# Adjacency mask built through a narrow DRAM copy and DMA transposes, with paired-row node order, in place of TensorE transposes

A Trainium2 kernel in Tile, reviewed for correctness before it was run.

## The reference

~~~python
import numpy as np
import jax
import jax.numpy as jnp
def _softmax(x, axis=-1):
    return jax.nn.softmax(x, axis=axis)
def _gelu(x):
    return jax.nn.gelu(x, approximate=True)
def _silu(x):
    return jax.nn.silu(x)
def _sigmoid(x):
    return jax.nn.sigmoid(x)
def _layernorm(x, axis=-1, eps=1e-5):
    m = jnp.mean(x, axis=axis, keepdims=True)
    v = jnp.var(x, axis=axis, keepdims=True)
    return (x - m) / jnp.sqrt(v + eps)
def _scatter_add(tgt, idx, src, axis=0):
    return tgt.at[idx].add(src)
def _segment_sum(src, seg, n):
    return jax.ops.segment_sum(src, seg, n)
kernel_name = 'mk_adj_preln_d4_adj_256_c664c3'
def setup_inputs(seed: int = 0):
    np.random.seed(seed)
    _w = jnp.asarray
    def _rec_inputs():
        import jax
        import jax.numpy as jnp
        _gk = jax.random.key(seed)
        x = -0.0002928 + 1 * jax.random.normal(jax.random.fold_in(_gk, 1), (16, 1024, 256), jnp.float32)
        _a = jax.random.bernoulli(jax.random.fold_in(_gk, 2), 0.00390625, (16, 1024, 1024))
        _a = jnp.logical_or(_a, jnp.swapaxes(_a, -1, -2))
        _a = jnp.logical_or(_a, jnp.eye(1024, dtype=bool))
        adj = _a.astype(jnp.int32)
        return x, adj
    x, adj = _rec_inputs()
    def _L0_gnn_setup():
        import jax, jax.numpy as jnp
        import numpy as np
        NEG_INF = -1000000000.0
        SLOPE = 0.2
        key = jax.random.key(seed)
        k1, k2, k3, k4 = jax.random.split(key, 4)
        B, N, Fin, Fout = (16, 1024, 256, 256)
        h = jax.random.normal(k1, (B, N, Fin), dtype=jnp.float32)
        adj = jax.random.randint(k2, (B, N, N), 0, 2, dtype=jnp.int32)
        W = jax.random.normal(k3, (Fin, Fout), dtype=jnp.float32) * (1.0 / np.sqrt(Fin))
        a = jax.random.normal(k4, (2 * Fout,), dtype=jnp.float32) * (1.0 / np.sqrt(2 * Fout))
        return {'h': h, 'adj': adj, 'W': W, 'a': a}
    _L0_gnn_all = _L0_gnn_setup()
    _L0_gnn_in = {k: v for k, v in _L0_gnn_all.items() if k in ('W', 'a', )}
    del _L0_gnn_all
    def _L1_gnn_setup():
        import jax, jax.numpy as jnp
        import numpy as np
        ALPHA = 0.2
        key = jax.random.key(seed)
        k1, k2, k3, k4 = jax.random.split(key, 4)
        B, N, F_IN, F_OUT = (4, 4096, 256, 256)
        h = jax.random.normal(k1, (B, N, F_IN), dtype=jnp.float32)
        adj = jax.random.randint(k2, (B, N, N), 0, 2, dtype=jnp.int32)
        std_W = 1.414 * np.sqrt(2.0 / (F_IN + F_OUT))
        W = jax.random.normal(k3, (F_IN, F_OUT), dtype=jnp.float32) * std_W
        std_a = 1.414 * np.sqrt(2.0 / (1 + 2 * F_OUT))
        a = jax.random.normal(k4, (1, 2 * F_OUT), dtype=jnp.float32) * std_a
        return {'h': h, 'adj': adj, 'W': W, 'a': a}
    _L1_gnn_all = _L1_gnn_setup()
    _L1_gnn_in = {k: v for k, v in _L1_gnn_all.items() if k in ('W', 'a', )}
    del _L1_gnn_all
    def _L2_gnn_setup():
        import jax, jax.numpy as jnp
        import numpy as np
        B, N, F = (4, 2048, 256)
        NEG = -9000000000000000.0
        key = jax.random.key(seed)
        k1, k2, k3, k4 = jax.random.split(key, 4)
        x = jax.random.normal(k1, (B, N, F), dtype=jnp.float32)
        adj = jax.random.randint(k2, (B, N, N), 0, 2, dtype=jnp.int32)
        W = jax.random.normal(k3, (F, F), dtype=jnp.float32) * 0.07
        a = jax.random.normal(k4, (2 * F, 1), dtype=jnp.float32) * 0.07
        return {'x': x, 'adj': adj, 'W': W, 'a': a}
    _L2_gnn_all = _L2_gnn_setup()
    _L2_gnn_in = {k: v for k, v in _L2_gnn_all.items() if k in ('W', 'a', )}
    del _L2_gnn_all
    def _L3_gnn_setup():
        import jax, jax.numpy as jnp
        import numpy as np
        B, N, D = (8, 1024, 256)
        H, HO = (4, 64)
        T = 5
        NEG = -1000000000.0
        EPS = 1e-06
        key = jax.random.key(seed)
        ks = jax.random.split(key, 6)
        nodes_embed = jax.random.normal(ks[0], (B, N, D), dtype=jnp.float32)
        node_adj = jax.random.randint(ks[1], (B, N, N), 0, T + 1)
        W = jax.random.normal(ks[2], (H, D, HO), dtype=jnp.float32) * (1.0 / np.sqrt(D))
        a_src = jax.random.normal(ks[3], (H, T, HO), dtype=jnp.float32) * 0.1
        a_dst = jax.random.normal(ks[4], (H, T, HO), dtype=jnp.float32) * 0.1
        bias = jnp.zeros((H, HO), dtype=jnp.float32)
        ln_gamma = jnp.ones((H, HO), dtype=jnp.float32)
        ln_beta = jnp.zeros((H, HO), dtype=jnp.float32)
        return {'nodes_embed': nodes_embed, 'node_adj': node_adj, 'W': W, 'a_src': a_src, 'a_dst': a_dst, 'bias': bias, 'ln_gamma': ln_gamma, 'ln_beta': ln_beta}
    _L3_gnn_all = _L3_gnn_setup()
    _L3_gnn_in = {k: v for k, v in _L3_gnn_all.items() if k in ('W', 'a_src', 'a_dst', 'bias', 'ln_gamma', 'ln_beta', )}
    del _L3_gnn_all
    return {
        "x": x,
        "adj": adj,
        "L0_gnn_W": _L0_gnn_in["W"],
        "L0_gnn_a": _L0_gnn_in["a"],
        "L1_gnn_W": _L1_gnn_in["W"],
        "L1_gnn_a": _L1_gnn_in["a"],
        "L2_gnn_W": _L2_gnn_in["W"],
        "L2_gnn_a": _L2_gnn_in["a"],
        "L3_gnn_W": _L3_gnn_in["W"],
        "L3_gnn_a_src": _L3_gnn_in["a_src"],
        "L3_gnn_a_dst": _L3_gnn_in["a_dst"],
        "L3_gnn_bias": _L3_gnn_in["bias"],
        "L3_gnn_ln_gamma": _L3_gnn_in["ln_gamma"],
        "L3_gnn_ln_beta": _L3_gnn_in["ln_beta"],
    }
def reference(x, adj, L0_gnn_W, L0_gnn_a, L1_gnn_W, L1_gnn_a, L2_gnn_W, L2_gnn_a, L3_gnn_W, L3_gnn_a_src, L3_gnn_a_dst, L3_gnn_bias, L3_gnn_ln_gamma, L3_gnn_ln_beta):
    import jax
    import jax.numpy as jnp
    def _L0_gnn_ref(h, adj, W, a):
        import jax, jax.numpy as jnp
        import numpy as np
        NEG_INF = -1000000000.0
        SLOPE = 0.2
        Fout = W.shape[1]
        Wh = jnp.einsum('bnf,fo->bno', h, W)
        a1, a2 = (a[:Fout], a[Fout:])
        f1 = Wh @ a1
        f2 = Wh @ a2
        e = jax.nn.leaky_relu(f1[:, :, None] + f2[:, None, :], negative_slope=SLOPE)
        e = jnp.where(adj == 0, NEG_INF, e)
        attention = jax.nn.softmax(e, axis=-1)
        h_prime = jnp.einsum('bij,bjo->bio', attention, Wh)
        return h_prime
    def _L1_gnn_ref(h, adj, W, a):
        import jax, jax.numpy as jnp
        import numpy as np
        ALPHA = 0.2
        F_out = W.shape[1]
        Hh = jnp.einsum('bni,io->bno', h, W)
        a_src = a[0, :F_out]
        a_dst = a[0, F_out:]
        s = jnp.einsum('bno,o->bn', Hh, a_src)
        d = jnp.einsum('bno,o->bn', Hh, a_dst)
        logits = s[:, :, None] + d[:, None, :]
        e = jnp.where(adj != 0, jnp.exp(-jax.nn.leaky_relu(logits, negative_slope=ALPHA)), jnp.zeros((), dtype=Hh.dtype))
        rowsum = jnp.sum(e, axis=-1, keepdims=True)
        rowsum = jnp.where(rowsum == 0.0, 1.0, rowsum)
        h_prime = jnp.einsum('bnm,bmo->bno', e, Hh) / rowsum
        return jax.nn.elu(h_prime)
    def _L2_gnn_ref(x, adj, W, a):
        import jax, jax.numpy as jnp
        import numpy as np
        B, N, F = (4, 2048, 256)
        NEG = -9000000000000000.0
        h = jnp.einsum('bnf,fg->bng', x, W)
        f_src = h @ a[:F, 0]
        f_dst = h @ a[F:, 0]
        e = jax.nn.relu(f_src[:, :, None] + f_dst[:, None, :])
        att = jnp.where(adj > 0, e, NEG)
        att = jax.nn.softmax(att, axis=2)
        h_prime = jnp.einsum('bnm,bmf->bnf', att, h)
        return jax.nn.elu(h_prime)
    def _L3_gnn_ref(nodes_embed, node_adj, W, a_src, a_dst, bias, ln_gamma, ln_beta):
        import jax, jax.numpy as jnp
        import numpy as np
        B, N, D = (8, 1024, 256)
        H, HO = (4, 64)
        T = 5
        NEG = -1000000000.0
        EPS = 1e-06
        h = jnp.einsum('bnd,hde->bhne', nodes_embed, W)
        e_src = jnp.einsum('bhne,hte->bhtn', h, a_src)
        e_dst = jnp.einsum('bhne,hte->bhtn', h, a_dst)
        n_types = a_src.shape[1]
        weight = jnp.zeros(h.shape[:2] + (h.shape[2], h.shape[2]), dtype=h.dtype)
        for t in range(n_types):
            mask = (node_adj == t + 1).astype(h.dtype)[:, None]
            weight = weight + mask * (e_src[:, :, t, :, None] + e_dst[:, :, t, None, :])
        weight = jax.nn.leaky_relu(weight, negative_slope=0.01)
        weight = jnp.where(node_adj[:, None] == 0, NEG, weight)
        attention = jax.nn.softmax(weight, axis=-1)
        dst = jnp.einsum('bhij,bhje->bhie', attention, h) + bias[None, :, None, :]
        out = jax.nn.relu(dst) + h
        mu = out.mean(axis=-1, keepdims=True)
        var = out.var(axis=-1, keepdims=True)
        out = (out - mu) / jnp.sqrt(var + EPS) * ln_gamma[None, :, None, :] + ln_beta[None, :, None, :]
        b, hh, n, e = out.shape
        return out.transpose(0, 2, 1, 3).reshape(b, n, hh * e)
    h = jnp.maximum(_layernorm(x, axis=-1), 0.0)
    x = x + _L0_gnn_ref(h, adj, L0_gnn_W, L0_gnn_a)
    h = jnp.maximum(_layernorm(x, axis=-1), 0.0)
    x = x + _L1_gnn_ref(h, adj, L1_gnn_W, L1_gnn_a)
    h = jnp.maximum(_layernorm(x, axis=-1), 0.0)
    x = x + _L2_gnn_ref(h, adj, L2_gnn_W, L2_gnn_a)
    h = jnp.maximum(_layernorm(x, axis=-1), 0.0)
    x = x + _L3_gnn_ref(h, adj, L3_gnn_W, L3_gnn_a_src, L3_gnn_a_dst, L3_gnn_bias, L3_gnn_ln_gamma, L3_gnn_ln_beta)
    return x
~~~

## The kernel before

This version passed the check below.

~~~python
from contextlib import ExitStack
from itertools import chain, islice
import concourse.bass as bass
import concourse.tile as tile
from concourse import mybir
from concourse._compat import with_exitstack
from concourse.bass import ts
from concourse.masks import make_identity
F32 = mybir.dt.float32
BF = mybir.dt.bfloat16
U8 = mybir.dt.uint8
I16 = mybir.dt.int16
I32 = mybir.dt.int32
AF = mybir.ActivationFunctionType
ALU = mybir.AluOpType
AX = mybir.AxisListType
P = 128
BIG = 1e30
FMAX = 3e38
TINY = 1e-35
LN_EPS = 1e-5
L3_EPS = 1e-6
SLOPE = 0.2
L3_SLOPE = 0.01
REACH = 75.0
def on_all_partitions(ap: bass.AP, n: int) -> bass.AP:
    return bass.AP(tensor=ap.tensor, offset=ap.offset, ap=[[0, P], [1, n]])
@with_exitstack
def short_path(ctx: ExitStack, tc: tile.TileContext, ins: dict, out: bass.AP, bad: bass.AP):
    nc = tc.nc
    x, adj = ins["x"], ins["adj"]
    B, N, D = x.shape
    H, T, E = ins["L3_a_src"].shape
    NI = N // P
    NK = D // P
    HALF = 512
    NH = N // HALF
    NG = HALF // P
    EXT = [3, 3, 3, 3 * H]
    AHEAD = 2
    LAG = 120.0
    const = ctx.enter_context(tc.tile_pool(name="const", bufs=1))
    nodes = ctx.enter_context(tc.tile_pool(name="nodes", bufs=3))
    adjs = ctx.enter_context(tc.tile_pool(name="adjs", bufs=3))
    wide = ctx.enter_context(tc.tile_pool(name="wide", bufs=2))
    psum = ctx.enter_context(tc.tile_pool(name="psum", bufs=2, space=bass.MemoryType.PSUM))
    ident = const.tile([P, P], F32, name="ident")
    make_identity(nc, ident)
    ident_b = const.tile([P, P], BF, name="ident_b")
    nc.vector.tensor_copy(ident_b, ident)
    minus_half = const.tile([P, 1], F32, name="minus_half")
    nc.vector.memset(minus_half, -0.5)
    ones = const.tile([P, P], F32, name="ones")
    nc.vector.memset(ones, 1.0)
    squares = const.tile([P, B, NI], F32, name="squares")
    inverses = const.tile([P, B, NI], F32, name="inverses")
    xs, masks = {}, {}
    def load(b: int):
        xs[b] = nodes.tile([P, NI, D], F32, name="x_b")
        nc.sync.dma_start(xs[b], x[b].rearrange("(i p) f -> p i f", p=P))
        mask = masks[b] = nodes.tile([P, NI, N], U8, name="mask")
        fetched = {}
        def fetch(i: int):
            fetched[i] = adjs.tile([P, N], BF, name="adj_i")
            nc.gpsimd.dma_start(fetched[i], adj[b, ts(i, P), :])
        for i in range(AHEAD):
            fetch(i)
        yield
        for i in range(NI):
            if i + AHEAD < NI:
                fetch(i + AHEAD)
            adj_i = fetched.pop(i)
            every = wide.tile([P, N], BF, name="wide")
            nc.scalar.activation(
                every, adj_i, AF.Square, bias=minus_half, accum_out=squares[:, b, i : i + 1]
            )
            turned = psum.tile([P, NI, P], BF, name="misc")
            for j in range(NI):
                nc.tensor.transpose(turned[:, j, :], adj_i[:, ts(j, P)], ident_b)
            nc.scalar.copy(mask[:, :, ts(i, P)], turned)
            yield
    edges = ctx.enter_context(tc.tile_pool(name="edges", bufs=NI))
    single = ctx.enter_context(tc.tile_pool(name="single", bufs=1))
    work = ctx.enter_context(tc.tile_pool(name="work", bufs=3))
    small = ctx.enter_context(tc.tile_pool(name="small", bufs=6))
    W = [const.tile([P, NK, D + e], F32, name=f"W{l}") for l, e in enumerate(EXT)]
    wa = const.tile([P, NK, 3 + H, 2], F32, name="wa")
    bias = const.tile([P, D], F32, name="bias")
    gamma = const.tile([P, D], F32, name="gamma")
    beta = const.tile([P, D], F32, name="beta")
    def prepare():
        forms = [
            (SLOPE, 1 - SLOPE, SLOPE - 1),
            (-SLOPE, SLOPE - 1, 1 - SLOPE),
            (0.0, 1.0, -1.0),
            (L3_SLOPE, 1 - L3_SLOPE, L3_SLOPE - 1),
        ]
        scratch = [edges.tile([P, N], F32, name="weights0") for _ in EXT]
        def extend(l: int):
            n = EXT[l] // 3
            for c, factor in enumerate(forms[l]):
                nc.vector.tensor_scalar_mul(
                    W[l][:, :, D + c * n : D + (c + 1) * n],
                    wa[:, :, l : l + n, 0 if c == 2 else 1],
                    factor,
                )
        def fetch(l: int):
            if l < 3:
                nc.sync.dma_start(
                    W[l][:, :, :D], ins[f"L{l}_W"].rearrange("(k p) o -> p k o", p=P)
                )
                nc.sync.dma_start(scratch[l][:, : 2 * D], on_all_partitions(ins[f"L{l}_a"], 2 * D))
                return
            for k in range(NK):
                nc.sync.dma_start(
                    W[3][:, k, :D].rearrange("p (h e) -> p h e", h=H),
                    ins["L3_W"][:, ts(k, P), :].rearrange("h p e -> p h e"),
                )
            for s, name in enumerate(("L3_a_src", "L3_a_dst")):
                first = ins[name]
                nc.sync.dma_start(
                    scratch[3][:, ts(s, D)].rearrange("p (h e) -> p h e", h=H),
                    bass.AP(tensor=first.tensor, offset=first.offset, ap=[[0, P], [T * E, H], [1, E]]),
                )
            for t, a in ((bias, ins["L3_bias"]), (gamma, ins["L3_gamma"]), (beta, ins["L3_beta"])):
                nc.sync.dma_start(t, on_all_partitions(a, D))
        fetch(0)
        for l in range(3):
            if l == 0:
                yield
            fetch(l + 1)
            for k in range(NK):
                for s in range(2):
                    prod = work.tile([P, D], F32, name="above", bufs=2)
                    nc.vector.tensor_tensor_reduce(
                        prod, W[l][:, k, :D], scratch[l][:, ts(s, D)], op0=ALU.mult, op1=ALU.add,
                        scale=1.0, scalar=0.0, accum_out=wa[:, k, l, s : s + 1],
                    )
            extend(l)
            yield
        for s in range(2):
            for k in range(NK):
                prod = work.tile([P, D], F32, name="above", bufs=2)
                nc.vector.tensor_mul(prod, W[3][:, k, :D], scratch[3][:, ts(s, D)])
                nc.vector.tensor_reduce(
                    wa[:, k, 3:, s], prod.rearrange("p (h e) -> p h e", h=H), AX.X, ALU.add
                )
        extend(3)
        nc.vector.tensor_scalar_add(beta, beta, -2.0)
        groups = (3 + H) * 2
        wa2 = small.tile([P, NK, groups], F32, name="wa2", bufs=1)
        nc.vector.tensor_mul(wa2, wa.rearrange("p k g s -> p k (g s)"), wa.rearrange("p k g s -> p k (g s)"))
        norms = psum.tile([P, 3 + H, 2], F32, name="misc")
        for k in range(NK):
            nc.tensor.matmul(
                norms.rearrange("p g s -> p (g s)"), ones, wa2[:, k],
                start=(k == 0), stop=(k == NK - 1),
            )
        both = small.tile([P, 3 + H], F32, name="both", bufs=1)
        nc.vector.tensor_reduce(both, norms, AX.X, ALU.add)
        worst = small.tile([P, 1], F32, name="worst", bufs=1)
        nc.vector.tensor_reduce(worst, both, AX.X, ALU.max)
        nc.vector.tensor_scalar(bad, worst, REACH * REACH / (2.0 * D), None, op0=ALU.is_gt)
        yield
    def inverse_root(var: bass.AP, n: int, eps: float, scale: float = 1.0) -> bass.AP:
        r = small.tile([P, n], F32, name=f"rstd{n}")
        nc.vector.tensor_scalar(r, var, scale, eps, op0=ALU.mult, op1=ALU.add)
        nc.gpsimd.tensor_tensor(r, r, minus_half.to_broadcast([P, n]), op=ALU.pow)
        return r
    def accumulator(b: int) -> bass.AP:
        return psum.tile([P, HALF], F32, name=f"acc{b % 2}")
    def project(b: int, l: int, xb: bass.AP, pair: int, evict):
        mv = small.tile([P, 2, nc.vector.BN_AGGR_DIM], F32, name="mv")
        for n in range(2):
            stats = small.tile([P, nc.vector.BN_STATS_DIM], F32, name="stats")
            nc.vector.bn_stats(stats, xb[:, 2 * pair + n, :])
            nc.vector.bn_aggr(mv[:, n, :], stats)
        rstd = inverse_root(mv[:, :, 1], 2, LN_EPS)
        centered = work.tile([P, 2, D], F32, name="centered", bufs=3)
        for n in range(2):
            nc.vector.tensor_scalar(
                centered[:, n, :], xb[:, 2 * pair + n, :], mv[:, n, 0:1], 0.0,
                op0=ALU.subtract, op1=ALU.max,
            )
        yield 0.5
        turned = psum.tile([P, NK, 2 * P], F32, name="misc")
        for n in range(2):
            for k in range(NK):
                nc.tensor.transpose(turned[:, k, ts(n, P)], centered[:, n, ts(k, P)], ident)
        hT = wide.tile([P, NK, 2 * P], F32, name="hT", bufs=3)
        nc.scalar.copy(hT, turned)
        yield 1.0
        for n in range(2):
            projected = accumulator(b)[:, : D + EXT[l]]
            for k in range(NK):
                nc.tensor.matmul(
                    projected, hT[:, k, ts(n, P)], W[l][:, k, :],
                    start=(k == 0), stop=(k == NK - 1),
                )
            evict(2 * pair + n, projected, rstd[:, n : n + 1])
        yield 2.5
    row_taken = []
    def weigh(b: int, column, c, op, into: list):
        while row_taken:
            yield 0.25
        row_taken.append(b)
        r = psum.tile([P, N], F32, name="row", bufs=1)
        for i in range(NI):
            nc.tensor.transpose(r[:, ts(i, P)], column(i).to_broadcast([P, P]), ident)
        yield 0.5
        for j in range(NI):
            w = edges.tile([P, N], F32, name=f"weights{b % 2}")
            nc.vector.scalar_tensor_tensor(w, r, c(j), masks[b][:, j, :], op0=op, op1=ALU.mult)
            into.append(w)
            if j == NI - 1:
                row_taken.pop()
            yield 0.5
    def start(behind, b: int):
        for t in behind:
            if row_taken == [b]:
                return
            yield t
    def inverse(inv: bass.AP, total: bass.AP):
        nc.vector.tensor_scalar_max(inv, total, TINY)
        nc.vector.reciprocal(inv, inv)
    def add_elu(xi: bass.AP, acc: bass.AP):
        inv = small.tile([P, 1], F32, name="inv")
        inverse(inv, acc[:, D : D + 1])
        below = work.tile([P, D], F32, name="below", bufs=2)
        nc.scalar.activation(below, acc[:, :D], AF.Exp, scale=inv)
        above = work.tile([P, D], F32, name="above", bufs=2)
        nc.vector.tensor_scalar(above, acc[:, :D], inv, 0.0, op0=ALU.mult, op1=ALU.max)
        nc.vector.scalar_tensor_tensor(above, below, 1.0, above, op0=ALU.min, op1=ALU.add)
        nc.gpsimd.tensor_add(xi, xi, above)
    def batch(b: int):
        xb = xs.pop(b)
        if b == 0:
            next(preparing)
        coming = load(b + 2) if b + 2 < B else iter(())
        def begin(l: int):
            V = nodes.tile([P, NI, H, E + 1], F32, name="V", bufs=4).rearrange("p i h e -> p i (h e)")
            def evict(i: int, projected: bass.AP, rstd: bass.AP):
                nc.scalar.activation(V[:, i, D : D + 3], projected[:, D:], AF.Exp, scale=rstd)
                if l == 2:
                    nc.scalar.mul(V[:, i, :D], projected[:, :D], rstd)
                else:
                    nc.vector.tensor_scalar(
                        V[:, i, :D], projected[:, :D], rstd, V[:, i, D : D + 1],
                        op0=ALU.mult, op1=ALU.mult,
                    )
            return V, evict
        last = {}
        def begin3():
            h3 = last["h3"] = single.tile([P, NI, D], F32, name="h3")
            V3 = nodes.tile([P, NI, H, E + 1], F32, name="V", bufs=4)
            ex = last["ex"] = small.tile([P, NI, 3 * H], F32, name="ex", bufs=2)
            def evict3(i: int, projected: bass.AP, rstd: bass.AP):
                nc.scalar.activation(ex[:, i, :], projected[:, D:], AF.Exp, scale=rstd)
                nc.scalar.mul(h3[:, i, :], projected[:, :D], rstd)
                q = ex[:, i, :H].unsqueeze(2)
                nc.gpsimd.tensor_mul(
                    V3[:, i, :, :E], h3[:, i, :].rearrange("p (h e) -> p h e", h=H),
                    q.to_broadcast([P, H, E]),
                )
                nc.gpsimd.tensor_copy(V3[:, i, :, E:], q)
                nc.gpsimd.tensor_add(xb[:, i, :], xb[:, i, :], beta)
            return V3, evict3
        def attend(l: int, V: bass.AP, finish, then: int):
            weights = []
            behind = weigh(
                b, lambda i: V[:, i, D + 2 : D + 3], lambda j: V[:, j, D + 1 : D + 2],
                ALU.min if l == 1 else ALU.max, weights,
            )
            yield from start(behind, b)
            following = begin(then) if then < 3 else begin3()
            steps = iter(())
            accs = {}
            def product(i: int, j: int):
                if j == 0:
                    accs[i] = accumulator(b)[:, : D + 1]
                nc.tensor.matmul(
                    accs[i], weights[j][:, ts(i, P)], V[:, j, : D + 1],
                    start=(j == 0), stop=(j == NI - 1),
                )
            for j in range(NI):
                next(behind)
                product(0, j)
                product(1, j)
                yield 0.9
            for _ in behind:
                pass
            for i in range(NI):
                if i > 1:
                    for j in range(NI):
                        product(i, j)
                acc = accs.pop(i)
                finish(i, acc)
                if i != 0:
                    yield 3.6
                if i % 2 == 1:
                    yield from steps
                    steps = project(b, then, xb, i // 2, following[1])
                yield from islice(steps, 1)
            yield 1.0
            yield from steps
            return following[0]
        def finish0(i: int, acc: bass.AP):
            inv = inverses[:, b, i : i + 1]
            inverse(inv, acc[:, D : D + 1])
            nc.vector.scalar_tensor_tensor(
                xb[:, i, :], acc[:, :D], inv, xb[:, i, :], op0=ALU.mult, op1=ALU.add
            )
        def finish(i: int, acc: bass.AP):
            add_elu(xb[:, i, :], acc)
        V, evict = begin(0)
        pairs = [project(b, 0, xb, pair, evict) for pair in range(NI // 2)]
        for n in range(NI // 2 + 2):
            for pair in range(max(n - 2, 0), min(n + 1, NI // 2)):
                yield from islice(pairs[pair], 1)
        for steps in pairs:
            yield from steps
        if b == 0:
            for _ in chain(loading, preparing):
                pass
        V = yield from attend(0, V, finish0, 1)
        V = yield from attend(1, V, finish, 2)
        V3 = yield from attend(2, V, finish, 3)
        h3, ex = last["h3"], last["ex"]
        y = single.tile([P, NI, H, E], F32, name="y")
        normed = []
        shape = [P, NI, E]
        def center(h: int):
            yh = y[:, :, h, :]
            head = ts(h, E)
            nc.gpsimd.tensor_add(yh, yh, bias[:, head].unsqueeze(1).to_broadcast(shape))
            nc.vector.scalar_tensor_tensor(yh, yh, 0.0, h3[:, :, head], op0=ALU.max, op1=ALU.add)
            mean = small.tile([P, NI], F32, name="mean")
            nc.vector.tensor_reduce(mean, yh, AX.X, ALU.add)
            nc.vector.tensor_scalar_mul(mean, mean, 1.0 / E)
            nc.vector.tensor_sub(yh, yh, mean.unsqueeze(2).to_broadcast(shape))
            square = wide.tile(shape, F32, name="wide")
            nc.scalar.activation(square, yh, AF.Square)
            var = small.tile([P, NI], F32, name="var")
            nc.vector.tensor_reduce(var, square, AX.X, ALU.add)
            return yh, head, inverse_root(var, NI, L3_EPS, 1.0 / E)
        def rescale(yh: bass.AP, head, rstd: bass.AP):
            nc.vector.tensor_mul(yh, yh, rstd.unsqueeze(2).to_broadcast(shape))
            nc.gpsimd.tensor_mul(yh, yh, gamma[:, head].unsqueeze(1).to_broadcast(shape))
            nc.gpsimd.tensor_add(yh, yh, xb[:, :, head])
        weights = []
        def weigh3(h: int):
            if h == H:
                return iter(())
            return weigh(
                b, lambda i: ex[:, i, 2 * H + h : 2 * H + h + 1],
                lambda j: ex[:, j, H + h : H + h + 1], ALU.max, weights,
            )
        behind = weigh3(0)
        yield from start(behind, b)
        for n in range(H * NH):
            h, g = divmod(n, NH)
            if g == NH - 1:
                behind = weigh3(h + 1)
                yield from start(behind, b)
            accT = accumulator(b)[: E + 1, :]
            for j in range(NI):
                if n == 0:
                    next(behind)
                nc.tensor.matmul(
                    accT, V3[:, j, h, :], weights[h * NI + j][:, ts(g, HALF)],
                    start=(j == 0), stop=(j == NI - 1),
                )
                if n > 0:
                    next(behind, None)
                yield 0.9
            for _ in behind:
                pass
            sums = wide.tile([E + 1, HALF], F32, name="sums")
            nc.scalar.copy(sums, accT)
            next(coming, None)
            yield 0.5
            acc = psum.tile([P, NG, E + 1], F32, name="misc")
            for i in range(NG):
                nc.tensor.transpose(acc[:, i, :], sums[:, ts(i, P)], ident[: E + 1, : E + 1])
            inv = small.tile([P, NG], F32, name="inv4")
            inverse(inv, acc[:, :, E])
            nc.vector.tensor_mul(
                y[:, ts(g, NG), h, :], acc[:, :, :E], inv.unsqueeze(2).to_broadcast([P, NG, E])
            )
            yield 0.5
            if g == NH - 1:
                if h > 0:
                    rescale(*normed.pop())
                normed.append(center(h))
                yield 1.0
        for _ in coming:
            pass
        rescale(*normed.pop())
        for g in range(NH):
            nc.sync.dma_start(
                out[b, ts(g, HALF), :].rearrange("(i p) f -> p i f", p=P),
                y[:, ts(g, NG)].rearrange("p i h e -> p i (h e)"),
            )
        yield 1.0
    def stream(first: int):
        if first:
            for _ in load(first):
                yield 2.0
        for b in range(first, B, 2):
            yield from batch(b)
    loading, preparing = load(0), prepare()
    next(loading)
    next(preparing)
    streams = [[0.0, stream(0)], [LAG, stream(1)]]
    while streams:
        ahead = min(streams, key=lambda s: s[0])
        t = next(ahead[1], None)
        if t is None:
            streams.remove(ahead)
        else:
            ahead[0] += t
    worst = small.tile([P, 1], F32, name="worst_squares")
    nc.vector.tensor_reduce(worst, squares, AX.XY, ALU.max)
    nc.vector.tensor_scalar(worst, worst, N / 4.0 + 1.0, None, op0=ALU.is_gt)
    nc.vector.tensor_max(bad, bad, worst)
    worst = small.tile([P, 1], F32, name="worst_inverses")
    nc.vector.tensor_reduce(worst, inverses, AX.XY, ALU.max)
    nc.vector.tensor_scalar(worst, worst, 0.5 / TINY, None, op0=ALU.is_gt)
    nc.vector.tensor_max(bad, bad, worst)
@with_exitstack
def general_path(ctx: ExitStack, tc: tile.TileContext, ins: dict, out: bass.AP):
    nc = tc.nc
    x, adj = ins["x"], ins["adj"]
    B, N, D = x.shape
    H, T, E = ins["L3_a_src"].shape
    NI = N // P
    NK = D // P
    HALF = 512
    NH = N // HALF
    S = D
    COLS = [D + 1, D + 2, D + 1, D + H * T]
    const = ctx.enter_context(tc.tile_pool(name="g_const", bufs=1))
    nodes = ctx.enter_context(tc.tile_pool(name="g_nodes", bufs=1))
    ident = const.tile([P, P], F32, name="g_ident")
    make_identity(nc, ident)
    minus_half = const.tile([P, 1], F32, name="g_minus_half")
    nc.vector.memset(minus_half, -0.5)
    W = [const.tile([P, NK, c], F32, name=f"g_W{l}") for l, c in enumerate(COLS)]
    Wd = [const.tile([P, NK, 1 if l < 3 else H * T], F32, name=f"g_Wd{l}") for l in range(4)]
    for l in range(3):
        nc.sync.dma_start(W[l][:, :, :D], ins[f"L{l}_W"].rearrange("(k p) o -> p k o", p=P))
    for k in range(NK):
        nc.sync.dma_start(
            W[3][:, k, :D].rearrange("p (h e) -> p h e", h=H),
            ins["L3_W"][:, ts(k, P), :].rearrange("h p e -> p h e"),
        )
    bias = const.tile([P, D], F32, name="g_bias")
    gamma = const.tile([P, D], F32, name="g_gamma")
    beta = const.tile([P, D], F32, name="g_beta")
    for t, a in ((bias, ins["L3_bias"]), (gamma, ins["L3_gamma"]), (beta, ins["L3_beta"])):
        nc.sync.dma_start(t, on_all_partitions(a, D))
    with tc.tile_pool(name="g_prep", bufs=2) as prep:
        forms = [((SLOPE - 1.0,), -1.0), ((1.0 - SLOPE, -SLOPE), 1.0), ((1.0,), -1.0)]
        for l in range(3):
            a_b = prep.tile([P, 2, D], F32, name="g_a_b")
            nc.sync.dma_start(
                a_b.rearrange("p s o -> p (s o)"), on_all_partitions(ins[f"L{l}_a"], 2 * D)
            )
            for k in range(NK):
                wa = prep.tile([P, 2], F32, name="g_wa")
                for s in range(2):
                    prod = prep.tile([P, D], F32, name="g_prod")
                    nc.vector.tensor_tensor_reduce(
                        prod, W[l][:, k, :D], a_b[:, s, :], op0=ALU.mult, op1=ALU.add,
                        scale=1.0, scalar=0.0, accum_out=wa[:, s : s + 1],
                    )
                for n, factor in enumerate(forms[l][0]):
                    nc.vector.tensor_scalar_mul(W[l][:, k, S + n : S + n + 1], wa[:, 0:1], factor)
                nc.vector.tensor_scalar_mul(Wd[l][:, k, :], wa[:, 1:2], forms[l][1])
        for s, name in enumerate(("L3_a_src", "L3_a_dst")):
            a_b3 = prep.tile([P, H, T, E], F32, name="g_a_b3")
            nc.sync.dma_start(
                a_b3.rearrange("p h t e -> p (h t e)"), on_all_partitions(ins[name], H * T * E)
            )
            for k in range(NK):
                wa3 = prep.tile([P, H, T], F32, name="g_wa3")
                for t in range(T):
                    prod3 = prep.tile([P, H, E], F32, name="g_prod3")
                    nc.vector.tensor_mul(
                        prod3, W[3][:, k, :D].rearrange("p (h e) -> p h e", h=H), a_b3[:, :, t, :]
                    )
                    nc.vector.tensor_reduce(wa3[:, :, t], prod3, AX.X, ALU.add)
                nc.vector.tensor_scalar_mul(
                    W[3][:, k, S:] if s == 0 else Wd[3][:, k, :],
                    wa3.rearrange("p h t -> p (h t)"), -1.0,
                )
    work = ctx.enter_context(tc.tile_pool(name="g_work", bufs=1))
    small = ctx.enter_context(tc.tile_pool(name="g_small", bufs=2))
    psum = ctx.enter_context(tc.tile_pool(name="g_psum", bufs=1, space=bass.MemoryType.PSUM))
    def inverse_root(var: bass.AP, n: int, eps: float) -> bass.AP:
        r = small.tile([P, n], F32, name=f"g_rstd{n}")
        nc.vector.tensor_scalar_add(r, var, eps)
        nc.gpsimd.tensor_tensor(r, r, minus_half.to_broadcast([P, n]), op=ALU.pow)
        return r
    def project(l: int, xb: bass.AP):
        hT = nodes.tile([P, NK, N], F32, name="g_hT")
        Wh = nodes.tile([P, NI, COLS[3]], F32, name="g_Wh")
        for i in range(NI):
            stats = small.tile([P, nc.vector.BN_STATS_DIM], F32, name="g_stats")
            mv = small.tile([P, nc.vector.BN_AGGR_DIM], F32, name="g_mv")
            nc.vector.bn_stats(stats, xb[:, i, :])
            nc.vector.bn_aggr(mv, stats)
            rstd = inverse_root(mv[:, 1:2], 1, LN_EPS)
            xn = work.tile([P, D], F32, name="g_xn")
            nc.vector.tensor_scalar(
                xn, xb[:, i, :], mv[:, 0:1], rstd, op0=ALU.subtract, op1=ALU.mult
            )
            turned = psum.tile([P, NK, P], F32, name="g_misc")
            for k in range(NK):
                nc.tensor.transpose(turned[:, k, :], xn[:, ts(k, P)], ident)
            nc.vector.tensor_scalar_max(hT[:, :, ts(i, P)], turned, 0.0)
            projected = psum.tile([P, COLS[l]], F32, name="g_misc")
            for k in range(NK):
                nc.tensor.matmul(
                    projected, hT[:, k, ts(i, P)], W[l][:, k, :], start=(k == 0), stop=(k == NK - 1)
                )
            nc.scalar.copy(Wh[:, i, : COLS[l]], projected)
        return hT, Wh
    def row(l: int, c: int, hT: bass.AP) -> bass.AP:
        p = psum.tile([P, N], F32, name="g_wide")
        for h in range(NH):
            for k in range(NK):
                nc.tensor.matmul(
                    p[:, ts(h, HALF)],
                    Wd[l][:, k, c : c + 1].to_broadcast([P, P]),
                    hT[:, k, ts(h, HALF)],
                    start=(k == 0),
                    stop=(k == NK - 1),
                )
        return p
    def row_pair(l: int, hT: bass.AP, slope: float | None) -> bass.AP:
        r = work.tile([P, T, N], F32, name="g_rows")
        p = row(l, 0, hT)
        nc.scalar.copy(r[:, 0, :], p)
        if slope is not None:
            nc.vector.tensor_scalar_mul(r[:, 1, :], p, slope)
        return r
    def leaky(r: bass.AP, s: bass.AP, op) -> bass.AP:
        f = work.tile([P, N], F32, name="g_f")
        nc.vector.scalar_tensor_tensor(f, r[:, 0, :], s, r[:, 1, :], op0=ALU.add, op1=op)
        return f
    def attend(f: bass.AP, non_edges: bass.AP, values, width: int, shift: bass.AP | None = None):
        masked = work.tile([P, N], F32, name="g_masked")
        least = small.tile([P, 1], F32, name="g_least")
        nc.vector.tensor_tensor_reduce(
            masked, f, non_edges, op0=ALU.add, op1=ALU.min, scale=1.0, scalar=FMAX, accum_out=least
        )
        weights = work.tile([P, N], F32, name="g_weights")
        total = small.tile([P, 1], F32, name="g_total")
        nc.scalar.activation(
            weights, masked, AF.Exp, bias=least if shift is None else shift, scale=-1.0,
            accum_out=total,
        )
        turned = psum.tile([P, N], F32, name="g_wide")
        for j in range(NI):
            nc.tensor.transpose(turned[:, ts(j, P)], weights[:, ts(j, P)], ident)
        weightsT = work.tile([P, N], F32, name="g_weightsT")
        nc.scalar.copy(weightsT, turned)
        acc = psum.tile([P, width], F32, name="g_acc")
        for j in range(NI):
            nc.tensor.matmul(
                acc, weightsT[:, ts(j, P)], values(j), start=(j == 0), stop=(j == NI - 1)
            )
        return acc, total
    def inverse(total: bass.AP) -> bass.AP:
        r = small.tile([P, 1], F32, name="g_inverse")
        nc.vector.reciprocal(r, total)
        return r
    def add_elu(xi: bass.AP, acc: bass.AP, inv: bass.AP):
        below = work.tile([P, D], F32, name="g_below")
        nc.vector.tensor_scalar(below, acc, inv, 0.0, op0=ALU.mult, op1=ALU.min)
        above = work.tile([P, D], F32, name="g_above")
        nc.vector.tensor_scalar(above, acc, inv, 0.0, op0=ALU.mult, op1=ALU.max)
        nc.scalar.activation(below, below, AF.Exp)
        nc.vector.scalar_tensor_tensor(above, below, -1.0, above, op0=ALU.add, op1=ALU.add)
        nc.gpsimd.tensor_add(xi, xi, above)
    def add_normed_heads(i: int, xb: bass.AP, y: bass.AP, Wh: bass.AP):
        yi = y[:, i, :]
        nc.vector.scalar_tensor_tensor(yi, yi, 0.0, Wh[:, i, :D], op0=ALU.max, op1=ALU.add)
        stats = small.tile([P, H, nc.vector.BN_STATS_DIM], F32, name="g_stats_h")
        mv = small.tile([P, H, nc.vector.BN_AGGR_DIM], F32, name="g_mv_h")
        for h in range(H):
            nc.vector.bn_stats(stats[:, h, :], yi[:, ts(h, E)])
            nc.vector.bn_aggr(mv[:, h, :], stats[:, h, :])
        rstd = inverse_root(mv[:, :, 1], H, L3_EPS)
        for h in range(H):
            yh, xh = yi[:, ts(h, E)], xb[:, i, ts(h, E)]
            nc.vector.scalar_tensor_tensor(
                yh, yh, mv[:, h, 0:1], gamma[:, ts(h, E)], op0=ALU.subtract, op1=ALU.mult
            )
            nc.vector.scalar_tensor_tensor(
                xh, yh, rstd[:, h : h + 1], xh, op0=ALU.mult, op1=ALU.add
            )
    def batch(b):
        xb = nodes.tile([P, NI, D], F32, name="g_x")
        nc.sync.dma_start(xb, x[bass.ds(b, 1)].rearrange("o (i p) f -> p (o i) f", p=P))
        adjb = nodes.tile([P, NI, N], BF, name="g_adj")
        no_edge = nodes.tile([P, NI, N], BF, name="g_no_edge")
        for i in range(NI):
            nc.gpsimd.dma_start(
                adjb[:, i, :], adj[bass.ds(b, 1), ts(i, P), :].rearrange("o p j -> (o p) j")
            )
            nc.vector.tensor_scalar(
                no_edge[:, i, :], adjb[:, i, :], 0.0, BIG, op0=ALU.is_equal, op1=ALU.mult
            )
        hT, Wh = project(0, xb)
        r = row_pair(0, hT, SLOPE)
        for i in range(NI):
            f = leaky(r, Wh[:, i, S : S + 1], ALU.min)
            acc, total = attend(f, no_edge[:, i, :], lambda j: Wh[:, j, :D], D)
            nc.vector.scalar_tensor_tensor(
                xb[:, i, :], acc, inverse(total), xb[:, i, :], op0=ALU.mult, op1=ALU.add
            )
        hT, Wh = project(1, xb)
        r = row_pair(1, hT, SLOPE)
        for i in range(NI):
            f = leaky(r, Wh[:, i, S : S + 1], ALU.max)
            acc, total = attend(
                f, no_edge[:, i, :], lambda j: Wh[:, j, :D], D, shift=Wh[:, i, S + 1 : S + 2]
            )
            nc.vector.scalar_tensor_tensor(
                total, total, 0.0, total, op0=ALU.is_equal, op1=ALU.add
            )
            add_elu(xb[:, i, :], acc, inverse(total))
        hT, Wh = project(2, xb)
        r = row_pair(2, hT, None)
        for i in range(NI):
            f = work.tile([P, N], F32, name="g_f")
            nc.vector.tensor_scalar(f, r[:, 0, :], Wh[:, i, S : S + 1], None, op0=ALU.min)
            not_above = work.tile([P, N], BF, name="g_mask")
            nc.vector.tensor_scalar(
                not_above, adjb[:, i, :], 0.0, BIG, op0=ALU.is_le, op1=ALU.mult
            )
            acc, total = attend(f, not_above, lambda j: Wh[:, j, :D], D)
            add_elu(xb[:, i, :], acc, inverse(total))
        hT, Wh = project(3, xb)
        for i in range(NI):
            nc.gpsimd.tensor_add(xb[:, i, :], xb[:, i, :], beta)
        y = nodes.tile([P, NI, D], F32, name="g_y")
        for h in range(H):
            r = work.tile([P, T, N], F32, name="g_rows")
            for t in range(T):
                nc.scalar.copy(r[:, t, :], row(3, h * T + t, hT))
            for i in range(NI):
                s = Wh[:, i, S + h * T : S + (h + 1) * T]
                score = work.tile([P, N], F32, name="g_score")
                first = work.tile([P, N], BF, name="g_mask")
                nc.vector.tensor_scalar(first, adjb[:, i, :], 1.0, None, op0=ALU.is_equal)
                nc.vector.scalar_tensor_tensor(
                    score, r[:, 0, :], s[:, 0:1], first, op0=ALU.add, op1=ALU.mult
                )
                for t in range(1, T):
                    of_type = work.tile([P, N], I16, name="g_of_type")
                    nc.vector.tensor_scalar(
                        of_type, adjb[:, i, :], t + 1.0, None, op0=ALU.is_equal
                    )
                    z = psum.tile([P, N], F32, name="g_wide")
                    nc.scalar.activation(z, r[:, t, :], AF.Identity, bias=s[:, t : t + 1])
                    nc.vector.copy_predicated(score, of_type, z)
                f = work.tile([P, N], F32, name="g_f")
                nc.vector.scalar_tensor_tensor(
                    f, score, L3_SLOPE, score, op0=ALU.mult, op1=ALU.min
                )
                acc, total = attend(f, no_edge[:, i, :], lambda j: Wh[:, j, ts(h, E)], E)
                nc.vector.scalar_tensor_tensor(
                    y[:, i, ts(h, E)], acc, inverse(total), bias[:, ts(h, E)],
                    op0=ALU.mult, op1=ALU.add,
                )
        for i in range(NI):
            add_normed_heads(i, xb, y, Wh)
        nc.sync.dma_start(out[bass.ds(b, 1)].rearrange("o (i p) f -> p (o i) f", p=P), xb)
    with tc.For_i(0, B, 1) as b:
        batch(b)
@with_exitstack
def tile_gat4(
    ctx: ExitStack,
    tc: tile.TileContext,
    x: bass.AP,
    adj: bass.AP,
    L0_W: bass.AP,
    L0_a: bass.AP,
    L1_W: bass.AP,
    L1_a: bass.AP,
    L2_W: bass.AP,
    L2_a: bass.AP,
    L3_W: bass.AP,
    L3_a_src: bass.AP,
    L3_a_dst: bass.AP,
    L3_bias: bass.AP,
    L3_gamma: bass.AP,
    L3_beta: bass.AP,
    out: bass.AP,
):
    nc = tc.nc
    ins = dict(
        x=x, adj=adj, L0_W=L0_W, L0_a=L0_a, L1_W=L1_W, L1_a=L1_a, L2_W=L2_W, L2_a=L2_a,
        L3_W=L3_W, L3_a_src=L3_a_src, L3_a_dst=L3_a_dst, L3_bias=L3_bias, L3_gamma=L3_gamma,
        L3_beta=L3_beta,
    )
    flags = ctx.enter_context(tc.tile_pool(name="flags", bufs=1))
    bad = flags.tile([P, 1], F32, name="bad")
    ones = flags.tile([P, 1], F32, name="ones_1")
    nc.vector.memset(ones, 1.0)
    n_bad = flags.tile([1, 1], I32, name="n_bad")
    short_path(tc, ins, out, bad)
    with tc.tile_pool(name="flag_psum", bufs=1, space=bass.MemoryType.PSUM) as psum:
        bads = psum.tile([1, 1], F32, name="bads")
        nc.tensor.matmul(bads, bad, ones, start=True, stop=True)
        nc.vector.tensor_copy(n_bad, bads)
    with tc.If(nc.values_load(n_bad[0:1, 0:1]) > 0):
        general_path(tc, ins, out)
_INS = [
    "x", "adj", "L0_gnn_W", "L0_gnn_a", "L1_gnn_W", "L1_gnn_a", "L2_gnn_W", "L2_gnn_a", "L3_gnn_W",
    "L3_gnn_a_src", "L3_gnn_a_dst", "L3_gnn_bias", "L3_gnn_ln_gamma", "L3_gnn_ln_beta",
]
def kernel(**inputs):
    import numpy as _np
    import concourse.bacc as _bacc
    import concourse.tile as _tile
    from concourse import mybir as _mybir
    from concourse.bass_utils import run_bass_kernel_spmd as _run
    nc = _bacc.Bacc("TRN2", target_bir_lowering=False, num_devices=1)
    arrays, args = {}, []
    for name in _INS:
        a = _np.ascontiguousarray(inputs[name])
        arrays[f"in_{name}_dram"] = a
        args.append(
            nc.dram_tensor(
                f"in_{name}_dram", a.shape, _mybir.dt.from_np(a.dtype), kind="ExternalInput"
            ).ap()
        )
    args.append(
        nc.dram_tensor(
            "out_0_dram", inputs["x"].shape, _mybir.dt.float32, kind="ExternalOutput"
        ).ap()
    )
    with _tile.TileContext(nc) as tc:
        tile_gat4(tc, *args)
    r = _run(nc, [arrays], core_ids=[0])
    return r.results[0]["out_0_dram"]
~~~

## The change

The transposed 0/1 edge mask no longer costs TensorE transposes, PSUM tiles or ScalarE copies. The int32 adjacency is cast to bytes in a DRAM scratch, then read back through the DMA transpose as two-byte elements, so each element carries two neighbouring source nodes. Nodes are therefore held as (block pair, partition, parity), and x, the mask and the output all use that order. The 0/1 validity check reads the int32 rows directly and squares them in place, and the casts for batch b+2 are issued one layer ahead.

~~~diff
--- before.py
+++ after.py
@@ -36,49 +36,50 @@
     HALF = 512
     NH = N // HALF
     NG = HALF // P
     EXT = [3, 3, 3, 3 * H]
-    AHEAD = 2
     LAG = 120.0
     const = ctx.enter_context(tc.tile_pool(name="const", bufs=1))
     nodes = ctx.enter_context(tc.tile_pool(name="nodes", bufs=3))
-    adjs = ctx.enter_context(tc.tile_pool(name="adjs", bufs=3))
+    adjs = ctx.enter_context(tc.tile_pool(name="adjs", bufs=2))
     wide = ctx.enter_context(tc.tile_pool(name="wide", bufs=2))
     psum = ctx.enter_context(tc.tile_pool(name="psum", bufs=2, space=bass.MemoryType.PSUM))
+    dram = ctx.enter_context(tc.tile_pool(name="dram", bufs=1, space=bass.MemoryType.DRAM))
     ident = const.tile([P, P], F32, name="ident")
     make_identity(nc, ident)
-    ident_b = const.tile([P, P], BF, name="ident_b")
-    nc.vector.tensor_copy(ident_b, ident)
     minus_half = const.tile([P, 1], F32, name="minus_half")
     nc.vector.memset(minus_half, -0.5)
     ones = const.tile([P, P], F32, name="ones")
     nc.vector.memset(ones, 1.0)
     squares = const.tile([P, B, NI], F32, name="squares")
     inverses = const.tile([P, B, NI], F32, name="inverses")
+    def in_blocks(a: bass.AP) -> bass.AP:
+        return a.rearrange("(c p t) f -> p c t f", p=P, t=2)
     xs, masks = {}, {}
+    narrows = [dram.tile([N, N // 2], BF, name=f"narrow{n}") for n in range(2)]
     def load(b: int):
+        narrow = narrows[b % 2]
+        rows = narrow.bitcast(U8).rearrange("(c t q) j -> c q t j", t=2, q=P)
+        for c in range(NI // 2):
+            cast = nc.gpsimd.dma_start(
+                rows[c], adj[b, ts(c, 2 * P), :].rearrange("(q t) j -> q t j", t=2)
+            )
+            tc.keep_in_program_order(cast)
+        yield
         xs[b] = nodes.tile([P, NI, D], F32, name="x_b")
-        nc.sync.dma_start(xs[b], x[b].rearrange("(i p) f -> p i f", p=P))
-        mask = masks[b] = nodes.tile([P, NI, N], U8, name="mask")
-        fetched = {}
-        def fetch(i: int):
-            fetched[i] = adjs.tile([P, N], BF, name="adj_i")
-            nc.gpsimd.dma_start(fetched[i], adj[b, ts(i, P), :])
-        for i in range(AHEAD):
-            fetch(i)
+        nc.sync.dma_start(xs[b].rearrange("p (c t) f -> p c t f", t=2), in_blocks(x[b]))
+        mask = masks[b] = nodes.tile([P, NI // 2, N, 2], U8, name="mask")
+        for c in range(NI // 2):
+            nc.sync.dma_start_transpose(
+                mask[:, c].rearrange("p n t -> p (n t)").bitcast(BF), narrow[:, ts(c, P)]
+            )
         yield
         for i in range(NI):
-            if i + AHEAD < NI:
-                fetch(i + AHEAD)
-            adj_i = fetched.pop(i)
-            every = wide.tile([P, N], BF, name="wide")
+            adj_i = adjs.tile([P, N], I32, name="adj_i")
+            tc.keep_in_program_order(nc.sync.dma_start(adj_i, adj[b, ts(i, P), :]))
             nc.scalar.activation(
-                every, adj_i, AF.Square, bias=minus_half, accum_out=squares[:, b, i : i + 1]
-            )
-            turned = psum.tile([P, NI, P], BF, name="misc")
-            for j in range(NI):
-                nc.tensor.transpose(turned[:, j, :], adj_i[:, ts(j, P)], ident_b)
-            nc.scalar.copy(mask[:, :, ts(i, P)], turned)
+                adj_i.bitcast(F32), adj_i, AF.Square, bias=minus_half, accum_out=squares[:, b, i : i + 1]
+            )
             yield
     edges = ctx.enter_context(tc.tile_pool(name="edges", bufs=NI))
     single = ctx.enter_context(tc.tile_pool(name="single", bufs=1))
     work = ctx.enter_context(tc.tile_pool(name="work", bufs=3))
@@ -209,9 +210,9 @@
             nc.tensor.transpose(r[:, ts(i, P)], column(i).to_broadcast([P, P]), ident)
         yield 0.5
         for j in range(NI):
             w = edges.tile([P, N], F32, name=f"weights{b % 2}")
-            nc.vector.scalar_tensor_tensor(w, r, c(j), masks[b][:, j, :], op0=op, op1=ALU.mult)
+            nc.vector.scalar_tensor_tensor(w, r, c(j), masks[b][:, j // 2, :, j % 2], op0=op, op1=ALU.mult)
             into.append(w)
             if j == NI - 1:
                 row_taken.pop()
             yield 0.5
@@ -319,12 +320,13 @@
                 yield from islice(pairs[pair], 1)
         for steps in pairs:
             yield from steps
         if b == 0:
-            for _ in chain(loading, preparing):
+            for _ in chain(preparing, loading):
                 pass
         V = yield from attend(0, V, finish0, 1)
         V = yield from attend(1, V, finish, 2)
+        next(coming, None)
         V3 = yield from attend(2, V, finish, 3)
         h3, ex = last["h3"], last["ex"]
         y = single.tile([P, NI, H, E], F32, name="y")
         normed = []
@@ -337,9 +339,9 @@
             mean = small.tile([P, NI], F32, name="mean")
             nc.vector.tensor_reduce(mean, yh, AX.X, ALU.add)
             nc.vector.tensor_scalar_mul(mean, mean, 1.0 / E)
             nc.vector.tensor_sub(yh, yh, mean.unsqueeze(2).to_broadcast(shape))
-            square = wide.tile(shape, F32, name="wide")
+            square = wide.tile(shape, F32, name="wide", bufs=1)
             nc.scalar.activation(square, yh, AF.Square)
             var = small.tile([P, NI], F32, name="var")
             nc.vector.tensor_reduce(var, square, AX.X, ALU.add)
             return yh, head, inverse_root(var, NI, L3_EPS, 1.0 / E)
@@ -396,11 +398,11 @@
         for _ in coming:
             pass
         rescale(*normed.pop())
         for g in range(NH):
-            nc.sync.dma_start(
-                out[b, ts(g, HALF), :].rearrange("(i p) f -> p i f", p=P),
-                y[:, ts(g, NG)].rearrange("p i h e -> p i (h e)"),
+            nc.gpsimd.dma_start(
+                in_blocks(out[b, ts(g, HALF), :]),
+                y[:, ts(g, NG)].rearrange("p (c t) h e -> p c t (h e)", t=2),
             )
         yield 1.0
     def stream(first: int):
         if first:
@@ -408,8 +410,9 @@
                 yield 2.0
         for b in range(first, B, 2):
             yield from batch(b)
     loading, preparing = load(0), prepare()
+    next(loading)
     next(loading)
     next(preparing)
     streams = [[0.0, stream(0)], [LAG, stream(1)]]
     while streams:
~~~

## The check

The check is the build for the chip, then a run in the instruction-level simulator with its race detector on. The run must end, and the outputs must be finite and agree with the reference within bounds. The ways it can end:

A. it passes
B. a data race: two accesses to the same memory (SBUF, PSUM or DRAM) that nothing orders, a PSUM bank conflict among them
C. a semaphore race: a wait that different increments can meet, or an increment or clear that is not ordered with a wait and can change what the wait sees
D. deadlock or hang: instructions wait on each other for ever, whether the build finds the cycle, the simulator stops, or the run times out
E. NaN or inf turns up in an output or on the way
F. wrong values: finite, but they differ from the reference by more than the check allows
G. a read of memory that was never written or still holds another tile's data, or an access out of bounds
H. the build refuses the kernel: no space, an operand or instruction that the hardware rules do not allow, or a check of the builder such as low-precision accumulation
I. the chip stops the program with an error

## The review, before the run

**Node order (F).** This is the riskiest part, since any mismatch gives finite wrong values.
- `rows[c]` views scratch row `c*256 + t*128 + q`. Its source, `"(q t) j -> q t j"`, supplies node `c*256 + 2q + t`. Mask column `n = (2c+t)*128 + q` is therefore that node.
- The transpose reads two-byte columns `ts(c, P)`. Column p holds bytes `c*256+2p` and `c*256+2p+1`, so `mask[p, c, n, t] = adj[node(n), c*256+2p+t]`.
- `masks[b][:, j // 2, :, j % 2]` thus selects source block `j = 2c+t`, with node `c*256+2p+t` on partition p.
- `in_blocks(x[b])` puts that same node at `xb[p, 2c+t]`. The row built in `weigh` runs over `i*128+p`, in the same order.
- The store uses `in_blocks` on 512 rows with `p (c t) h e`. Node `g*512+c*256+2p+t` meets block `4g+2c+t`, which is consistent.

**Shapes and bits.**
- The transpose goes from [1024, 128] to [128, 1024] in a 2-byte type, DRAM to SBUF, issued from sync. `mask[:, c]` starts at a multiple of 2048 bytes.
- The byte pairs 0x0000, 0x0001, 0x0100 and 0x0101 are not bf16 NaNs, and the DMA transpose only moves bits.
- The int32-to-uint8 cast is issued from gpsimd, which is where the Trainium skill's DMA page puts casting DMAs.

**Scratch ordering (B, G).**
- Four casts write all 1024 rows of `narrow`, and each transpose reads all rows of one column block. Tile must order every transpose behind all four casts across the U8 and BF views.
- The casts for b+2 reuse `narrows[b % 2]` after the transposes of b, a write-after-read on one tracked tile. The other stream has the other scratch.
- All transposes are on sync, so two transposing streams never meet.

**Slots and deadlock (D).**
- `x_b` and `mask` have three slots and are first written at n = 0 of the last phase. Live then are b, b+1 and b+2.
- `adj_i` has two slots. Each is freed by its own activation, which needs only that load and constants.
- `square` with one slot is written by ScalarE and read by the next reduce, with nothing nested.
- `load` now yields ten times instead of nine, so stream 1 starts batch 1 at 140 instead of 138. At its attend(1), about 205.4, it takes `row` before stream 0's n = 5 at 207.2. Stream 0 then waits it out, as it did before with a 2-unit shift.
- The relative phase therefore settles to the old one. Next round, `h3` of batch 1 is last read near 377.6 and `h3` of batch 2 first written near 379.6, so the single slot still works.
- `keep_in_program_order` on casts and adjacency loads only ties them to earlier work that does not depend on them.

**Space (H).** `adjs` goes from 3×2048 to 2×4096 bytes, `wide` from 2×2048 to 1×2048, and `ident_b` (256 bytes) is gone. The net is 256 bytes less per partition in a nearly full SBUF. PSUM stays at 8 banks: misc 2, row 2, acc 4.

**Validity check.**
- `adj_i.bitcast(F32), adj_i` is an in-place elementwise op of equal width. Its sum is 256 per row against a limit of 257, so the general path is not taken.
- Every `squares` column is written: load(0) is drained by `chain(preparing, loading)`, load(1) by `stream`, and the others by `for _ in coming`.
- `xs[0]` exists because `next(loading)` runs twice before the streams start.

**Other reads and stores.**
- `W0` is extended before the first projection, as before. `scratch` in `weights0` is finished before attend(0).
- The output store moved to gpsimd. It reads `y` after the Pool adds, and Tile orders both that and the reuse of the one `y` slot.

**Least trust:** the DRAM scratch written as U8 and read as BF, because everything rests on byte-accurate dependency tracking there. Next is whether the builder accepts the DRAM-to-DRAM cast and the bitcast transpose destination. No line shows either failing.

A 0.77, B 0.05, C 0.01, D 0.05, E 0.01, F 0.03, G 0.02, H 0.05, I 0.01

Forecast: A

## The result

The version passed the check. It also gave the right result on a Trainium2 chip.

## Which parts matter

Each of these was run through the same check:

- the change without its part at lines 341 to 341 (from `square = wide.tile(shape, F32, name="wide")`) of the kernel before: was refused by the build ("ValueError: Not enough space for pool "small" with 2.8125 kb per partition, max_allocated=0 in MemoryType.SB. There was 1.90625 kb per partition left /   Pool allocated at kernel.py:86 /   line 751, in kernel: tile_gat4(tc, *args)")

## Why

The check and the chip run both gave the right result. One part was run separately, and that run concerns space.

**Space.** `square = wide.tile(shape, F32, name="wide", bufs=1)` is needed for the build. A slot is 8 × 64 × 4 = 2048 bytes per partition. `adjs` grew from 3 × 2048 to 2 × 4096 bytes, and dropping `ident_b` gives back 256. With two `wide` slots the total is 1792 bytes above the earlier kernel. The build then refused pool "small", which wants 2.8125 kb where 1.90625 kb was left, a shortfall of 0.90625 kb. One slot returns 2 kb, which by that count leaves about 1.09 kb spare. The tag had also served the old `every` tile, which is gone. The remaining use is one ScalarE write followed by one reduce.

**Node order.** Four views must agree, and they do.
- Scratch row c·256 + t·128 + q receives node c·256 + 2q + t, through `"(q t) j -> q t j"`.
- The transpose moves two-byte elements, so partition p gets source bytes c·256 + 2p and c·256 + 2p + 1.
- `masks[b][:, j // 2, :, j % 2]` picks the byte for block j = 2c + t.
- `in_blocks` loads x and stores the output as `"(c p t) f -> p c t f"`, so block 2c + t on partition p holds node c·256 + 2p + t.

For example, node 1 sits on partition 0 of block 1. Had the store kept `"(i p) f -> p i f"`, that node would have gone to row 128: finite, wrong values (not run).

**The scratch.** The casts run from gpsimd and the transposes from sync, so issue order does not order them. `narrow` is a pool tile and both views, `narrow.bitcast(U8)` and `narrow[:, ts(c, P)]`, derive from it. Tile can therefore place the waits: each transpose reads all 1024 rows and needs all four casts. The casts for b + 2 write `narrows[b % 2]` again after the transposes of b. The race detector was on and reported nothing.

**Transposes.** They write SBUF, use a 2-byte type, start at multiples of 2048 bytes within the mask tile, and are issued only from sync. Casting DMAs stay on gpsimd. Both choices match the Trainium skill's "DMA: Bandwidth & Descriptors".

**Slots and order.** `load` now yields ten times instead of nine. The added call `next(coming, None)` before `attend(2, V, finish, 3)` takes the casts only. The step that first writes `x_b` and `mask` comes at n = 0 of the last phase, so three slots remain enough. Eight calls and the draining loop finish the nine remaining steps. The build found no cycle over slots.

**Validity check.** A 0/1 row sums to 1024 × 0.25 = 256 against 257. A single 2 adds 2.0 and gives 258. The sum is taken from the int32 data, so a value that the byte cast cannot hold is still seen.

**Not settled.** The test adjacency is symmetric, made with `jnp.logical_or(_a, jnp.swapaxes(_a, -1, -2))`. A mask with source and target exchanged under the same ordering would give the same result. That the direction is right rests on reading the code. By the code, `general_path` should not be taken with these inputs; no message above shows it. What `tc.keep_in_program_order` contributes was not isolated.

## On a chip

This version also gave the right result on a Trainium2 chip. The Trainium skill's "DMA: Bandwidth & Descriptors" reports silent corruption on trn2 when two transposing streams are in flight; the code avoids it by issuing every DMA transpose from sync. Whether the simulator would have reported that fault is shown by nothing above.

## The review in hindsight

The review was right, and the deciding step was following one node through all four views and finding the same formula, c·256 + 2p + t, in each. Its space count was also sound: "The net is 256 bytes less per partition in a nearly full SBUF." Against a kernel that built, this closes the question, and the refused run confirms how much hung on the single `wide` slot. It did not say that with two slots the total would rise by 1792 bytes.

Two gaps are real but small. It did not notice that the adjacency is symmetric, which means the check cannot tell the mask from its transpose; `jnp.swapaxes(_a, -1, -2)` in the inputs shows it. And "only ties them to earlier work that does not depend on them" about `keep_in_program_order` was asserted without walking the program order, though the build found no cycle.

## What to carry to other kernels

When a layout change packs two nodes into one transposed element, write the node formula for every view (input load, mask, row, output store) and compare them, because a mismatch can give finite wrong values. When a change enlarges one pool in a nearly full SBUF, add up the bytes of every pool it touches: here one 2 KiB slot decided whether the build went through. Look also at the symmetries of the test inputs, since they limit what a pass can show.
